# A change to a kernel

A Trainium2 kernel in raw Bass. Each change is traced through the code before it is run; then its result is given, and at the end why.

## The inputs

The reference program's inputs, by name, type and shape:

~~~text
x: float32 [3125, 128]
src: int32 [53125]
dst: int32 [53125]
edge_type_8: int32 [53125]
edge_weight: float32 [53125]
L1_gnn_W1: float32 [128, 256]
L1_gnn_asrc1: float32 [4, 64]
L1_gnn_adst1: float32 [4, 64]
L1_gnn_b1: float32 [64]
L1_gnn_g1: float32 [64]
L1_gnn_be1: float32 [64]
L1_gnn_W2: float32 [64, 256]
L1_gnn_asrc2: float32 [4, 64]
L1_gnn_adst2: float32 [4, 64]
L1_gnn_b2: float32 [64]
L1_gnn_g2: float32 [64]
L1_gnn_be2: float32 [64]
L1_gnn_Wo: float32 [64, 128]
L1_gnn_bo: float32 [128]
L2_gnn_W: float32 [8, 128, 128]
L2_gnn_W0: float32 [128, 128]
L3_gnn_Wq: float32 [128, 128]
L3_gnn_Wk: float32 [128, 128]
L3_gnn_Wv: float32 [128, 128]
L3_gnn_Wo: float32 [128, 128]
L3_gnn_bo: float32 [128]
L3_gnn_W1: float32 [128, 256]
L3_gnn_b1: float32 [256]
L3_gnn_W2: float32 [256, 128]
L3_gnn_b2: float32 [128]
L3_gnn_bn1_g: float32 [128]
L3_gnn_bn1_b: float32 [128]
L3_gnn_bn2_g: float32 [128]
L3_gnn_bn2_b: float32 [128]
~~~

## The kernel

This version passes the check below. Parts that the changes do not touch are left out, as marked.

~~~python
from contextlib import ExitStack, contextmanager
import numpy as np
import concourse.bass as bass
import concourse.mybir as mybir
P = 128
N = 3125
E = 53125
D = 128
NB = -(-N // P)
NP = NB * P
TAIL = N - (NB - 1) * P
CH = -(-E // P)
# ... lines 13 to 16 left out
SLOTS = -(-(-(-E // P) + NB + 1) // (G * Q)) * G * Q
GROUPS = SLOTS // G
ITERS = GROUPS // Q
BINS = NB + 1
SRC, REL, DST, WGT = range(4)
NF = 4
HOPS, ALPHA = 10, 0.1
HEADS, HID = 4, 64
NREL = 8
XH, DH = 8, 16
# ... lines 27 to 30 left out
CAP = 17
CAP_TAIL = 7
TILES = (NB - 1) * CAP + CAP_TAIL
RUN = 63
HALO = 64
AHEAD_COLS = CH + HALO
SHIFTS = [1 << k for k in range(6)]
CODE, KEEP, NEXT = range(3)
assert TILES < SLOTS and RUN < HALO and sum(SHIFTS) < HALO
f32 = mybir.dt.float32
f16 = mybir.dt.float16
bf16 = mybir.dt.bfloat16
i32 = mybir.dt.int32
# ... lines 44 to 48 left out
AX = mybir.AxisListType.X
# ... lines 50 to 72 left out
        self.nc, self.ctx, self.dram = nc, ctx, dram
        self.sems = []
    def sem(self, name):
        self.sems.append(self.nc.alloc_semaphore(name=name))
        return self.sems[-1]
# ... lines 78 to 81 left out
    def sb(self, ctx, name, shape, dt=f32):
        return ctx.enter_context(self.nc.sbuf_tensor(name, shape, dt))
    def banks(self, ctx, name, n, shape=(P, 512)):
        return [ctx.enter_context(self.nc.psum_tensor(f"{name}{i}", list(shape), f32)) for i in range(n)]
def chained(eng, sem, start=0):
    count = [start]
    def then(ins):
        count[0] = count[0] + 1
        ins.then_inc(sem, 1)
        eng.wait_ge(sem, count[0])
    return then
def edge_views(c):
    flat = c.x[:, :, :].rearrange("p b f -> p (b f)")
    wide, at = SLOT_PARTS * P * NF, SLOT_PARTS * P * NF + 2 * SLOTS
    c.by_slot = flat[0:CK, 0:wide].rearrange("p (k e) -> p k e", k=SLOT_PARTS)
    c.rel_image, c.wgt_image = flat[:, wide:wide + SLOTS].bitcast(i32), flat[:, wide + SLOTS:at]
    c.dst16 = flat[0:CK, at:at + SLOT_PARTS * P // 2].bitcast(f16).rearrange("p (k e) -> p k e", k=SLOT_PARTS)
def field(by_slot, f):
    return by_slot.rearrange("s k (e f) -> s k e f", f=NF)[:, :, :, f]
def order_edges(c):
    nc, d = c.nc, c.dram
    c.ident = c.sb(c.ctx, "ident", [P, P])
    c.iota_row = c.sb(c.ctx, "iota_row", [P, P])
    c.ones = c.sb(c.ctx, "ones", [P, P])
# ... lines 106 to 113 left out
    chunks = edges[0:P * CH, :].rearrange("(a e) f -> a e f", e=CH)
    blank_of = edges.rearrange("(p o e) f -> p o (e f)", p=P, o=3)
    BLANK = (P * CH + P) // P // 3 * NF
    LAST = P - 32
    W = AHEAD_COLS
    with ExitStack() as ctx:
        src_i, dst_i, typ_i, bin_i = (c.sb(ctx, f"ord_{n}", [P, W], i32) for n in ("src", "dst", "typ", "bin"))
        wgt_f = c.sb(ctx, "ord_wgt", [P, W + 1])
        change, loop, gone = (c.sb(ctx, f"ord_{n}", [P, W], f16) for n in ("change", "loop", "gone"))
        before, code, next_type, scaled_src, scaled_bin, scaled_type, plain_dst = (
            c.sb(ctx, f"ord_{n}", [P, W]) for n in ("before", "code", "next_type", "scaled_src", "scaled_bin", "scaled_type", "plain_dst"))
        bin16 = c.sb(ctx, "ord_bin16", [P, CH], f16)
# ... lines 126 to 132 stand in the diff
        below, upto = (c.sb(ctx, f"ord_{n}", [BINS, SLOT_PARTS, CK]) for n in ("below", "upto"))
        earlier, chunk_at, chunk_to = c.sb(ctx, "ord_earlier", [P, P]), c.sb(ctx, "ord_chunk_at", [64, 2]), c.sb(ctx, "ord_chunk_to", [64, 2], i32)
        slot_at, first, remaining = (c.sb(ctx, f"ord_{n}", [CK, SLOT_PARTS]) for n in ("slot_at", "first", "remaining"))
        start = c.sb(ctx, "ord_start", [CK, SLOT_PARTS], i32)
        filled = c.sb(ctx, "ord_filled", [CK, SLOT_PARTS, P])
        code_i, high_i, type_i = (c.sb(ctx, f"ord_{n}", [CK, SLOT_PARTS, P], i32) for n in ("code_i", "high_i", "type_i"))
        rise, run = c.sb(ctx, "ord_rise", [P, CH]), c.sb(ctx, "ord_run", [P, CH])
        ends, ends_row, least = c.sb(ctx, "ord_ends", [P, 3]), c.sb(ctx, "ord_ends_row", [1, 3, P]), c.sb(ctx, "ord_least", [1, 4])
        w1, vectors = c.sb(ctx, "ord_w1", [D, F + 2 * HEADS]), c.sb(ctx, "ord_vectors", [D, 2, F])
# ... lines 142 to 153 stand in the diff
                queue.dma_start(tile[odd * 64:odd * 64 + n, 0:W], bass.AP(flat.tensor, flat.offset + odd * CH, [[2 * CH, n], [1, W]])).then_inc(loaded, 16)
            queue.dma_start(tile[FULL:FULL + 1, 0:REST], flat[FULL * CH:E].rearrange("(p j) -> p j", p=1)).then_inc(loaded, 16)
        with every_engine(nc) as block:
            @block.sync
            def _(sp):
                sp.wait_ge(cleared, 4)
                load(sp, dst_i, "dst", dst_loaded)
# ... lines 161 to 167 left out
            def _(act):
# ... lines 169 to 183 left out
                nc.scalar.copy(rows[:, :, WGT], wgt_f[:, 0:W]).then_inc(rows_copied, 1)
                nc.scalar.copy(rows[:, :, NEXT], wgt_f[:, 1:W + 1]).then_inc(rows_copied, 1)
            @block.gpsimd
            def _(pool):
                p = nc.gpsimd
                p.iota(dst_i[LAST:P, :], [[1, W]], base=NP - REST, channel_multiplier=0).then_inc(cleared, 1)
# ... lines 190 to 192 left out
                p.memset(earlier[:, :], 1.0).then_inc(made, 1)
                p.memset(c.ident[:, :], 0.0).then_inc(made, 1)
                p.memset(c.ones[:, :], 1.0).then_inc(made, 1)
                p.iota(c.iota_row[:, :], [[1, P]], base=0, channel_multiplier=0, allow_small_or_imprecise_dtypes=True).then_inc(made, 1)
# ... lines 197 to 203 stand in the diff
                                    base=0, pattern=[[0 if odd else 1, 2], [1, 64]], channel_multiplier=-1).then_inc(const, 1)
                pool.wait_ge(const, 2)
                p.affine_select(out=c.ident[:, :], in_=c.ident[:, :], compare_op=ALU.not_equal, fill=1.0,
                                base=0, pattern=[[-1, P]], channel_multiplier=1).then_inc(const, 1)
                then = chained(pool, code_step)
                pool.wait_ge(scaled, 2)
                then(p.tensor_tensor(code[:, :], scaled_src[:, :], plain_dst[:, :], ALU.add))
                pool.wait_ge(scaled, 3)
# ... lines 212 to 217 stand in the diff
                p.iota(slot_at[:, :], [[CK * P, SLOT_PARTS]], base=0, channel_multiplier=P, allow_small_or_imprecise_dtypes=True).then_inc(const, 1)
                pool.wait_ge(blanked, 16)
                pool.wait_ge(chunks_known, 1)
                pool.wait_ge(closed, 1)
                pool.nop(nofuse=True)
                for odd in range(2):
                    p.indirect_dma_start(chunks, bass.IndirectOffsetOnAxis(ap=chunk_to[:, odd:odd + 1], axis=1),
                                         rows[odd * 64:(odd + 1) * 64, 0:CH, :].rearrange("p j f -> p (j f)"), None).then_inc(written, 16)
                    pool.wait_ge(written, 16 * (odd + 1))
                pool.wait_ge(starts, 1)
# ... lines 228 to 248 stand in the diff
                    last = nc.tensor.transpose(ps[4][0:1, k * P:(k + 1) * P], ends[:, k:k + 1], c.ident[:, :])
                last.then_inc(ends_turned, 1)
            @block.vector
            def _(dve):
# ... lines 253 to 261 left out
                v.tensor_scalar(bin_i[:, :], dst_i[:, :], 7, None, ALU.arith_shift_right).then_inc(split, 1)
                then(v.tensor_tensor(change[:, 0:W - 1], dst_i[:, 1:W], dst_i[:, 0:W - 1], ALU.not_equal))
                dve.wait_ge(src_loaded, 48)
                then(v.tensor_tensor(loop[:, :], src_i[:, :], dst_i[:, :], ALU.is_equal))
                then(v.scalar_tensor_tensor(gone[:, 1:W - 1], change[:, 0:W - 2], 0.0, loop[:, 1:W - 1], ALU.is_equal, ALU.mult))
                then(v.tensor_tensor(gone[:, 1:W - 1], gone[:, 1:W - 1], change[:, 1:W - 1], ALU.mult))
                then(v.memset(gone[:, CH:CH + 1], 0.0))
                then(v.tensor_tensor_scan(before[:, :], gone[:, :], gone[:, :], 0.0, ALU.add, ALU.max))
                dve.nop().then_inc(removed, 1)
# ... lines 271 to 281 stand in the diff
                for shift in SHIFTS:
                    reach -= shift
                    n = max(reach, CH)
                    then(v.tensor_scalar(moves[:, 0:n], keep[:, shift:shift + n], shift, None, ALU.bitwise_and))
                    then(v.copy_predicated(rows[:, 0:n, :], moves[:, 0:n].rearrange("p (j o) -> p j o", o=1).to_broadcast([P, n, NF]), rows[:, shift:shift + n, :]))
# ... lines 287 to 308 stand in the diff
                then(last)
                then(v.tensor_tensor(run[:, :], dst_i[:, 0:CH], dst_i[:, RUN:RUN + CH], ALU.is_equal))
                v.tensor_reduce(ends[:, 1:2], run[:, :], AX, ALU.max).then_inc(ends_known, 1)
# ... lines 312 to 318 left out
                dve.wait_ge(ends_turned, 1)
                then(v.tensor_copy(ends_row[:, :, :], ps[4][0:1, 0:3 * P].rearrange("p (t e) -> p t e", t=3)))
                then(v.tensor_reduce(least[:, 0:1], ends_row[:, 0, :], AX, ALU.min))
                then(v.tensor_scalar(c.uneven[:, :], least[:, 0:1], 0.0, None, ALU.is_lt))
                then(v.tensor_reduce(least[:, 1:2], ends_row[:, 1, :], AX, ALU.max))
                then(v.tensor_tensor(c.uneven[:, :], c.uneven[:, :], least[:, 1:2], ALU.max))
# ... lines 325 to 331 stand in the diff
                then(v.tensor_tensor(c.uneven[:, :], c.uneven[:, :], crowded[0:1, 0:1], ALU.max))
# ... lines 333 to 348 stand in the diff
    c.block_table = nc.dram_tensor("block_table", [1, SLOTS], i32).ap()
    with ExitStack() as ctx:
        c.bin_f = c.sb(ctx, "bin_f", [P, CH])
        c.rows = c.sb(ctx, "rows", [P, CH, NF])
        c.tot, c.pref, c.all_tot, c.slots, c.cum = (c.sb(ctx, n, [P, BINS]) for n in ("tot", "pref", "all_tot", "slots", "cum"))
        count_bins(c)
        place_by_counting(c)
def count_bins(c):
    nc, dram = c.nc, c.dram
    with ExitStack() as ctx:
        src_i, dst_i, typ_i, bin_i = (c.sb(ctx, n, [P, CH], i32) for n in ("src_i", "dst_i", "typ_i", "bin_i"))
        wgt_f, beyond = c.sb(ctx, "wgt_f", [P, CH]), c.sb(ctx, "beyond", [P, CH])
        in_bin = c.sb(ctx, "in_bin", [P, BINS, CH])
        before = c.sb(ctx, "before", [P, P])
        ones = c.sb(ctx, "ones_bins", [P, BINS])
# ... lines 364 to 368 left out
        ps = c.banks(ctx, "bin_ps", 3)
        cleared, loaded, consts, step, totals, sums, blocks, blocks_turned, row_known, listed = (
# ... lines 371 to 376 left out
        with every_engine(nc) as block:
            @block.gpsimd
            def _(pool):
# ... lines 380 to 383 left out
                nc.gpsimd.affine_select(out=before[:, :], in_=before[:, :], compare_op=ALU.is_gt, fill=0.0,
                                        base=0, pattern=[[1, P]], channel_multiplier=-1).then_inc(consts, 1)
# ... lines 386 to 451 left out
    nc, places, rows, bin_f = c.nc, c.places, c.rows, c.bin_f
# ... lines 453 to 457 left out
        rank, eq, scan, ones = (c.sb(ctx, n, [P, CH]) for n in ("rank", "eq", "scan", "ones_ch"))
        place = c.sb(ctx, "place", [P, CH], i32)
        empty = c.sb(ctx, "empty", [P, SLOTS, NF])
        base = c.sb(ctx, "base", [P, BINS])
# ... lines 462 to 528 left out
    nc, places = c.nc, c.places
    PAD = Q * G
    c.src, c.rel = (c.sb(ctx, f"{name}_{n}", [P, SLOTS + PAD], i32) for n in ("src", "rel"))
    c.dst, c.wgt = (c.sb(ctx, f"{name}_{n}", [P, SLOTS + PAD]) for n in ("dst", "wgt"))
    c.block_of_slot = c.sb(ctx, f"{name}_block_of_slot", [1, SLOTS + PAD], i32)
    with ExitStack() as tctx:
        by_slot = c.sb(tctx, f"{name}_by_slot", [CK, 4, P * NF])
        ps = c.banks(tctx, f"{name}_turn_ps", NF)
# ... lines 537 to 560 left out
def gather_program(c, pool, table, cols, stage, buf, staged, gathered, buffer_free, n0=0):
# ... lines 562 to 565 left out
        pool.nop(nofuse=True)
# ... lines 567 to 586 left out
    _, blocks = c.nc.values_load_multi_w_load_instructions(
        c.block_of_slot[0:1, ds(n * G, G)], engines=(engine,), min_val=0, max_val=NB - 1,
        skip_runtime_bounds_check_because="binning clamps them to NB - 1")
    return blocks
DVE, PE = mybir.EngineType.DVE, mybir.EngineType.PE
# ... lines 592 to 599 left out
    for _ in range(3):
# ... lines 601 to 666 left out
JW = VARIANTS * P
JH = JW // 2
HALF = -(-CAP // 2)
# ... lines 670 to 676 stand in the diff
ROW_TILES = SLOTS + 2
SPAN = P + 128
F = HEADS * HID
SLOT_PARTS = 4
CK = SLOTS // SLOT_PARTS
assert CK <= P and CK * SLOT_PARTS == SLOTS
assert FIELDS * VARIANTS == NB and RUN * 2 ** (BITS * (FIELDS - 1)) < 2 ** 24
def tiles_of(b):
    return range(b * CAP, b * CAP + (CAP if b < NB - 1 else CAP_TAIL))
def width(b):
    return P if b < NB - 1 else TAIL
def count_edges(c, counts):
# ... lines 689 to 691 left out
    with ExitStack() as ctx:
        src_i, dst = c.sb(ctx, "cnt_src", [P, SLOTS], i32), c.sb(ctx, "cnt_dst", [P, SLOTS])
        next16, cut16 = c.sb(ctx, "cnt_next16", [CK, SLOT_PARTS, P], f16), c.sb(ctx, "cnt_cut16", [CK, SLOT_PARTS, P], bf16)
        after, cut = c.sb(ctx, "cnt_after", [1, EDGE0 + 2 * P], f16), c.sb(ctx, "cnt_cut", [1, EDGE0 + 2 * P], bf16)
        column, unit, minus_unit = (c.sb(ctx, f"cnt_{n}", [P, SLOTS]) for n in ("column", "unit", "minus_unit"))
# ... lines 697 to 706 left out
        upto, degree_of = c.sb(ctx, "cnt_upto", [P, P]), c.sb(ctx, "cnt_degree", [P, NB])
        last_f, last_at = c.sb(ctx, "cnt_last_f", [P, NB]), c.sb(ctx, "cnt_last_at", [P, NB], i32)
        own_code = c.sb(ctx, "cnt_own_code", [P, NB], i32)
        ps = [ctx.enter_context(nc.psum_tensor(f"cnt_ps{i}", [P, 1024], f32)) for i in range(2)]
# ... lines 711 to 713 left out
        step, made, known, src_hot, dve_hot, act_hot, apart_known, used, as_int, digits, unpacked, degrees, totalled, checked = (
# ... lines 715 to 735 left out
        with every_engine(nc) as block:
            @block.gpsimd
            def _(pool):
                nc.gpsimd.iota(iota_s[:, :, :], [[1, P], [0, HALF]], base=0, channel_multiplier=0,
                               allow_small_or_imprecise_dtypes=True).then_inc(made, 1)
                nc.gpsimd.iota(iota_c[:, :], [[1, JW]], base=0, channel_multiplier=0,
                               allow_small_or_imprecise_dtypes=True).then_inc(made, 1)
                nc.gpsimd.memset(one[:, :], 1.0).then_inc(made, 1)
# ... lines 744 to 752 stand in the diff
                nc.gpsimd.memset(upto[:, :], 1.0).then_inc(consts, 1)
                pool.wait_ge(consts, 3)
# ... lines 755 to 762 stand in the diff
                        nc.gpsimd.memset(x[:, NB - 1, :], 0.0).then_inc(x_zeroed, 1)
# ... lines 764 to 770 stand in the diff
                sp.dma_start(row[EDGE0:EDGE0 + SLOTS * P].rearrange("(k s e) -> s k e", k=SLOT_PARTS, e=P), c.dst16).then_inc(rowed, 16)
                sp.dma_start(row[0:EDGE0].rearrange("(p e) -> p e", p=1), after[:, 0:EDGE0]).then_inc(rowed, 16)
                sp.dma_start(row[EDGE0 + SLOTS * P:].rearrange("(p e) -> p e", p=1), after[:, :]).then_inc(rowed, 16)
                sp.wait_ge(copied, 2)
                sp.dma_start(c.src_image, src_i[:, :]).then_inc(imaged, 16)
                sp.dma_start(c.dst_image, dst[:, :]).then_inc(imaged, 16)
# ... lines 777 to 780 left out
                sp.dma_start(next16[:, :, :], row[EDGE0 + 1:EDGE0 + 1 + SLOTS * P].rearrange("(k s e) -> s k e", k=SLOT_PARTS, e=P)).then_inc(following, 16)
                sp.wait_ge(cut_known, 1)
                sp.dma_start(cuts[EDGE0:EDGE0 + SLOTS * P].rearrange("(k s e) -> s k e", k=SLOT_PARTS, e=P), cut16[:, :, :]).then_inc(cut_rowed, 16)
# ... lines 784 to 840 left out
            def _(pe):
# ... lines 842 to 855 left out
                for b in range(NB):
# ... lines 857 to 860 left out
                    bank, ks = ps[b % 2], list(tiles_of(b))
# ... lines 862 to 881 left out
            def _(dve):
# ... lines 883 to 928 left out
                def own_edges(i):
                    lo, hi = LOTS[i][0], LOTS[i][-1] + 1
                    dve.wait_ge(own_landed[i], 16 * len(LOTS[i]))
                    keep = c.own_rows[:, lo:hi, KEEP].bitcast(i32)
# ... lines 933 to 936 left out
                    for b in LOTS[i]:
                        at = counts[:, b, b * P:b * P + width(b)]
                        last = v.scalar_tensor_tensor(at, c.ident[:, 0:width(b)], c.own_has[:, b:b + 1], at, ALU.mult, ALU.add, saturate=False)
                    then(last)
                for b in range(NB):
# ... lines 942 to 948 stand in the diff
                        g, at = group_of[k]
                        if at == 0:
# ... lines 951 to 973 left out
CHUNK = NB // 5
def propagate_dense(c, counts):
    nc = c.nc
    B = WIDE
    STEPS = (NB - 1) // B
    with ExitStack() as ctx:
# ... lines 980 to 984 left out
        first, cut_first = c.sb(ctx, "first", [P, 2, CHUNK, D]), c.sb(ctx, "cut_first", [P, CHUNK, D])
        s_new, own, cut = (cut_first[:, i, :] for i in range(3))
        norm_tiles = NormTiles(c, ctx, "hop_norm")
        ps = c.banks(ctx, "hop_ps", B + 1)
        step, summed, split, normed, scaled, widened, pool_widened, tail_widened = (
# ... lines 990 to 993 left out
        def column(b):
            return counts[:, :, b * P:b * P + (P if b < NB - 1 else TAIL_WIDE)]
        with every_engine(nc) as block:
            @block.tensor
            def _(pe):
                def product(b, bank, old, r0, at):
                    pe.wait_ge(split, r0 + NB + b - B + 1)
                    if bank == B:
                        columns = wide_tail
                    else:
                        columns = wide[bank]
# ... lines 1005 to 1044 left out
            def _(act):
                nc.scalar.copy(wide[0][:, :, :], column(0)).then_inc(widened, 1)
                act.wait_ge(normed, 1)
                for n, (lo, hi) in enumerate(chunks):
# ... lines 1049 to 1053 left out
                    if n + 1 < B - 1:
                        nc.scalar.copy(wide[n + 1][:, :, :], column(n + 1)).then_inc(widened, 1)
                for r in range(HOPS):
                    for b in range(0 if r else B, NB - 1):
                        if b % B < B - 1:
                            act.wait_ge(summed, last_use(r, b))
# ... lines 1060 to 1065 stand in the diff
                    for b in range(B - 1 if r else 2 * B - 1, NB - 1, B):
                        pool.wait_ge(summed, last_use(r, b))
                        nc.gpsimd.tensor_copy(wide[B - 1][:, :, :], column(b)).then_inc(pool_widened, 1)
            @block.vector
            def _(dve):
# ... lines 1071 to 1073 left out
                v.memset(own, 0.0).then_inc(normed, 1)
# ... lines 1075 to 1089 left out
                def update(b, bank, new, r0, m):
# ... lines 1091 to 1093 left out
                    at = parts[new][0:m, b, :] if isinstance(b, int) else parts[new][0:m, ds(b, 1), :].rearrange("p o f -> p (o f)")
# ... lines 1095 to 1114 left out
                for b in range(NB):
                    m, bank = width(b), b % B if b < NB - 1 else B
# ... lines 1117 to 1125 left out
def propagate_by_edges(c):
    nc = c.nc
    table = nc.dram_tensor("hop_table", [NP, D], f32).ap()
    with ExitStack() as ctx:
# ... lines 1130 to 1132 left out
        rows = c.sb(ctx, "rows_hop", [P, Q, G, D])
# ... lines 1134 to 1136 left out
        ps = c.banks(ctx, "hopedge_ps", Q)
        staged, hot, summed, added, step, scaled, tabled = (
            c.sem(f"hopedge_{n}") for n in ("staged", "hot", "summed", "added", "step", "scaled", "tabled"))
        gathered = [c.sem(f"hopedge_gathered{q}") for q in range(Q)]
# ... lines 1141 to 1209 left out
        ps = c.banks(ctx, "degedge_ps", 1)[0]
# ... lines 1211 to 1243 left out
    c.src_image, c.rel_in_slots = (nc.dram_tensor(f"{n}_image", [P, SLOTS], i32).ap() for n in ("src", "rel"))
    c.dst_image, c.wgt_in_slots = (nc.dram_tensor(f"{n}_image", [P, SLOTS], f32).ap() for n in ("dst", "wgt"))
# ... lines 1246 to 1278 left out
HOT_BLOCKS = 2
FW = F + HEADS
RW = FW + HEADS
# ... lines 1282 to 1288 stand in the diff
        self.stats = c.sb(ctx, f"{name}_stats", [P, m, 6])
        self.both = c.sb(ctx, f"{name}_both", [P, m, 2])
        self.var, self.tmp = (c.sb(ctx, f"{name}_{n}", [P, m]) for n in ("var", "tmp"))
# ... lines 1292 to 1310 left out
        last = v.bn_stats(t.stats[:, i, :], at(b))
    then(last)
    for i in range(m):
        last = v.bn_aggr(t.both[:, i, :], t.stats[:, i, :])
# ... lines 1315 to 1318 left out
        last = v.tensor_scalar(at(b), at(b), t.both[:, i, 0:1], root[:, i:i + 1], ALU.subtract, ALU.mult)
# ... lines 1320 to 1322 left out
        def sb(name, shape, dt=f32):
            return c.sb(ctx, f"t_{name}", shape, dt)
        M = HEADS * CAP
        self.src, self.rel = (sb(n, [P, SLOTS], i32) for n in ("src", "rel"))
        self.dst, self.wgt, self.last = (sb(n, [P, SLOTS]) for n in ("dst", "wgt", "last"))
        self.node = sb("node", [P, 1])
        self.rows = sb("rows", [P, RING_BLOCKS * CAP, RW])
# ... lines 1330 to 1364 left out
        self.sums = sb("sums", [P, len(SETS) * 6 + 16])
# ... lines 1366 to 1414 left out
        for i, blocks in enumerate(SETS):
# ... lines 1416 to 1435 left out
        c, t, blocks = self.c, self.t, SETS[i]
# ... lines 1437 to 1467 left out
        then = chained(dve, self.step)
# ... lines 1469 to 1476 left out
        last, dst = t.last[:, 0:TILES], t.dst[:, 0:TILES]
# ... lines 1478 to 1487 left out
        then = chained(dve, self.late_step)
# ... lines 1489 to 1513 left out
        c, t, blocks = self.c, self.t, SETS[i]
# ... lines 1515 to 1526 left out
        c, t, blocks = self.c, self.t, SETS[i]
# ... lines 1528 to 1547 left out
    def dve_mix(self, dve, blocks):
        pass
    def dve(self, dve, layer, i):
        dve.wait_ge(self.out, SETS[i][-1] + 1)
        then = chained(dve, self.step, 4 * i)
        parts_of_scores(self.c, then, self.t, SETS[i]).then_inc(self.known, 1)
        dve.wait_ge(self.known, i + 1)
class IntoRelations:
# ... lines 1556 to 1559 left out
        self.turned, self.copied, self.done, self.added, self.normed, self.step, self.x_turned, self.x_copied, self.x_done, self.x_out = (
            c.sem(f"into_rel_{n}") for n in ("turned", "copied", "products", "added", "normed", "step", "x_turned", "x_copied", "x_products", "x_out"))
# ... lines 1562 to 1565 left out
        c, t, blocks = self.c, self.t, SETS[i]
# ... lines 1567 to 1590 left out
    def pe_last(self, pe):
        c, t, blocks = self.c, self.t, SETS[-1]
        n, k0 = len(blocks), 3 * blocks[0]
        self.pe_turn(pe, len(SETS) - 1)
        for j in range(n):
            columns = t.turned_all[:, j * P:(j + 1) * P]
# ... lines 1597 to 1610 left out
        c, t, blocks = self.c, self.t, SETS[-1]
# ... lines 1612 to 1615 left out
        rows = self.table.rearrange("(r n) f -> n r f", r=NREL)
# ... lines 1617 to 1627 left out
    def dve_last(self, dve):
        t, blocks = self.t, SETS[-1]
        for j, b in enumerate(blocks):
            dve.wait_ge(self.tabled[b % STAGES], 16 * (b // STAGES))
            dve.wait_ge(self.x_done, 3 * blocks[0] + 2 * j + 2)
            self.c.nc.vector.tensor_copy(t.stage[:, b % STAGES, 4 * D:NREL * D], t.pr[1][:, 0:4 * D]).then_inc(self.x_out_dve, 1)
    def mix(self, dve, b):
        c, t, v = self.c, self.t, self.c.nc.vector
        then = chained(dve, self.mix_step, b * NREL)
        total = t.own[:, b, 0:D]
        for r in range(NREL):
            last = v.scalar_tensor_tensor(total, t.stage[:, b % STAGES, r * D:(r + 1) * D], t.own_rel[:, r, b:b + 1], total, ALU.mult, ALU.add)
            then(last)
# ... lines 1641 to 1648 stand in the diff
        c, t, blocks = self.c, self.t, SETS[i]
        pe.wait_ge(self.normed, i + 1)
        pe.wait_ge(self.added, self.early)
# ... lines 1652 to 1664 left out
    def act_late(self, act, i, blocks):
# ... lines 1666 to 1672 left out
        rows = self.table.rearrange("(r n) f -> n r f", r=NREL)
        for b in blocks:
# ... lines 1675 to 1683 left out
            act.dma_start(rows[b * P:(b + 1) * P, :, :], t.stage[:, b % STAGES, :].rearrange("p (r f) -> p r f", r=NREL)).then_inc(self.tabled[b % STAGES], 16)
    def dve(self, dve, layer, i):
        c, t, blocks, v = self.c, self.t, SETS[i], self.c.nc.vector
# ... lines 1687 to 1691 left out
        then = chained(dve, self.step, NORM_STEPS * i)
        norm_set(c, then, t.norm, blocks, lambda b: c.x[:, b, :]).then_inc(self.normed, 1)
        dve.wait_ge(self.normed, i + 1)
LATE = {}
# ... lines 1696 to 1702 stand in the diff
    n = len(tiles_of(b))
    return [range(lo, min(lo + 3, n)) for lo in range(0, n, 3)]
TRIPLES = [sum(len(triples_of(n)) for n in range(b)) for b in range(NB + 1)]
def arrived(b):
    return 16 * sum(len(tiles_of(n)) for n in range(b % RING_BLOCKS, b + 1, RING_BLOCKS))
# ... lines 1708 to 1724 left out
        last = v.tensor_tensor(t.onehot[:, hot_at(ks[lo]):hot_at(ks[lo]) + m, :], t.iota.rearrange("p (o d) -> p o d", o=1).to_broadcast([P, m, P]),
                               t.dst[:, ks[lo]:ks[lo] + m].rearrange("p (j o) -> p j o", o=1).to_broadcast([P, m, P]), ALU.is_equal)
    return last
class TurnedHots:
    def __init__(self, c, name):
        self.wide, self.apart_made, self.turned_made, self.looked = (c.sem(f"{name}_{n}") for n in ("wide", "apart", "turned", "looked"))
    def sp(self, sp, row, earlier=None, enter=None):
# ... lines 1732 to 1736 left out
        for b in range(NB):
# ... lines 1738 to 1741 left out
            at, n = EDGE0 + b * CAP * P, len(tiles_of(b)) * P
# ... lines 1743 to 1754 left out
class Layer(TurnedHots):
    def __init__(self, c, t, number, table, tabled, known, after):
        self.c, self.t, self.table, self.after = c, t, table, after
# ... lines 1758 to 1764 left out
        self.gathered = [c.sem(f"{name}_gathered{q}") for q in range(RING_BLOCKS)]
# ... lines 1766 to 1780 left out
    def act(self, act):
        c, t = self.c, self.t
        def own_weight(b):
# ... lines 1784 to 1790 left out
            for h in range(HEADS):
                at = t.own[:, b, h * HID:(h + 1) * HID]
# ... lines 1793 to 1900 left out
    def dve(self, dve, enter=None):
        c, t, v = self.c, self.t, self.c.nc.vector
        then = chained(dve, self.step)
# ... lines 1904 to 1935 left out
        def messages(b):
            dve.wait_ge(self.exped, b + 1)
            for tiles in triples_of(b):
                if b == NB - 1 and tiles[0] + 3 >= len(tiles_of(b)):
                    at_nodes(b - 1)
                at, m = slot(b * CAP) + tiles[0], len(tiles)
# ... lines 1942 to 1962 left out
        def norm(i):
            blocks = SETS[i]
            at = t.hidden[:, blocks[0]:blocks[-1] + 1, 0:HID]
# ... lines 1966 to 1971 left out
        for b in range(NB - 2):
# ... lines 1973 to 1983 left out
            if b - 1 in SET_DONE:
                self.after.dve(dve, self, SET_DONE[b - 1])
            if b == 1 and enter is not None:
# ... lines 1987 to 1994 stand in the diff
            close(x)
            make_hots(z)
# ... lines 1997 to 1999 left out
        if not self.after.closes_early:
# ... lines 2001 to 2035 left out
        c, t, blocks = self.c, self.t, SETS[i]
# ... lines 2037 to 2056 left out
        c, t, blocks = self.c, self.t, SETS[i]
# ... lines 2058 to 2090 left out
        c, t, blocks, v = self.c, self.t, SETS[i], self.c.nc.vector
# ... lines 2092 to 2094 left out
        then = chained(dve, self.own_step, self.own_steps)
# ... lines 2096 to 2101 left out
        then = chained(dve, self.step, 3 * i)
# ... lines 2103 to 2116 left out
        self.c, self.t, self.table, self.before, self.after = c, t, table, before, after
        self.tabled = before.tabled
        self.step, self.hot, self.summed, self.freed, self.normed = (c.sem(f"relations_{n}") for n in ("step", "hot", "summed", "freed", "normed"))
        self.gathered = [c.sem(f"relations_gathered{q}") for q in range(RING_BLOCKS)]
# ... lines 2121 to 2156 left out
        then = chained(dve, self.step)
# ... lines 2158 to 2193 left out
        c, t, blocks = self.c, self.t, SETS[i]
# ... lines 2195 to 2220 left out
        c, t, blocks, v = self.c, self.t, SETS[i], self.c.nc.vector
# ... lines 2222 to 2241 left out
        at = 2 * NP
# ... lines 2243 to 2264 left out
        for g, blocks in list(enumerate(CHUNKS))[:3] + [(5, CHUNKS[5]), (6, CHUNKS[6])] + list(enumerate(CHUNKS))[3:5]:
# ... lines 2266 to 2306 left out
        for g, blocks in enumerate(CHUNKS):
# ... lines 2308 to 2312 left out
        for g, blocks in enumerate(CHUNKS):
# ... lines 2314 to 2334 left out
        then = chained(dve, self.step)
# ... lines 2336 to 2394 left out
        self.c, self.t, self.table, self.before, self.after = c, t, table, before, after
# ... lines 2396 to 2548 left out
def layers_by_blocks(c, y):
    nc = c.nc
    tables = [nc.dram_tensor(f"gat_table{i + 1}", [NP, FW], f32).ap() for i in range(2)]
# ... lines 2552 to 2668 left out
def attend(c, name, source, k, w_in, asrc_in, adst_in, bias_in, g_in, b_in, hidden):
    nc = c.nc
    F = HEADS * HID
# ... lines 2672 to 2821 left out
def attention_sums(c, name, h_table, acc, es_node, ed_max, es_edge):
    nc = c.nc
    F = HEADS * HID
# ... lines 2825 to 3314 left out
~~~

## The check

Each version is built for the chip and then run in the instruction-level simulator with its race detector on. The run must end, and the outputs must be finite and agree with the reference within bounds. A version can fail by a data race, a semaphore race, a deadlock, NaN or inf, wrong values, a read of memory that it has not written, or a refusal by the build. The simulator fills memory that was never written with NaN and refuses most reads of bytes that still belong to an earlier tile. The race detector takes semaphore waits and drains, with what follows from them, as order. Queue order serves between TensorE's matmuls and transposes, except in the row-tile case below; on another engine it does not order a compute instruction's write after an earlier compute instruction's read, whatever the distance. It also counts as data races, when nothing orders them, two engines on one PSUM bank and 32-partition quadrant, reads included; two matmuls from different row tiles of one tiling mode into one bank and quadrant; and two Pool instructions in which different Q7 cores both read or both write the same 16 partitions, the cores being counted from each operand's start partition. A wait on an engine's compute instruction covers its earlier compute instructions. Most reads of SBUF or PSUM bytes last written under another tensor's name are refused, padding included.

## Change 1, to the kernel above

~~~diff
--- before.py
+++ after.py
@@ -126,7 +126,8 @@
         rows = c.sb(ctx, "ord_rows", [P, W, NF])
         blank = c.sb(ctx, "ord_blank", [P, BLANK])
         in_bin = c.sb(ctx, "ord_in_bin", [P, BINS, CH], f16)
-        tot, caps, over = (c.sb(ctx, f"ord_{n}", [P, BINS]) for n in ("tot", "caps", "over"))
+        caps, over = (c.sb(ctx, f"ord_{n}", [P, BINS]) for n in ("caps", "over"))
+        pick, spread_tot = c.sb(ctx, "ord_pick", [P, BINS, BINS], f16), c.sb(ctx, "ord_spread_tot", [BINS, BINS])
         all_tot, bin_end = c.sb(ctx, "ord_all_tot", [P, NB]), c.sb(ctx, "ord_bin_end", [P, NB])
         crowded = c.sb(ctx, "ord_crowded", [P, 1])
         column = c.sb(ctx, "ord_column", [BINS, 2])
@@ -142,12 +143,13 @@
         ps = c.banks(ctx, "ord_ps", 5)
         moves = ctx.enter_context(nc.psum_tensor("ord_moves", [P, W], i32))
         (cleared, made, const, dst_loaded, src_loaded, typ_loaded, wgt_loaded, weights, step, blank_known, blanked, gone_known, coded, code_step,
-         rows_copied, removed, chunk_sums, chunks_known, closed, written, totals, sums, columns, places, starts, gathered, ends_known, ends_turned,
+         rows_copied, removed, chunk_sums, chunks_known, closed, written, totals, sums, columns, places, starts, binned, spread_known, ends_known, ends_turned,
          prepared, imaged, split, scaled) = (
             c.sem(f"ord_{n}") for n in ("cleared", "made", "const", "dst_loaded", "src_loaded", "typ_loaded", "wgt_loaded", "weights", "step",
                                         "blank_known", "blanked", "gone_known", "coded", "code_step", "rows_copied", "removed", "chunk_sums",
-                                        "chunks_known", "closed", "written", "totals", "sums", "columns", "places", "starts", "gathered",
+                                        "chunks_known", "closed", "written", "totals", "sums", "columns", "places", "starts", "binned", "spread_known",
                                         "ends_known", "ends_turned", "prepared", "imaged", "split", "scaled"))
+        gathered = [c.sem(f"ord_gathered{h}") for h in range(2)]
         def load(queue, tile, name, loaded):
             flat = d[name]
             for odd, n in ((0, 64), (1, 63)):
@@ -197,7 +199,8 @@
                 p.memset(below[:, :, :], 1.0).then_inc(made, 1)
                 p.memset(upto[:, :, :], 1.0).then_inc(made, 1)
                 p.iota(chunk_at[:, :], [[CH, 2]], base=0, channel_multiplier=2 * CH, allow_small_or_imprecise_dtypes=True).then_inc(made, 1)
-                pool.wait_ge(made, 7)
+                p.memset(pick[:, :, :], 0.0).then_inc(made, 1)
+                pool.wait_ge(made, 8)
                 for odd in range(2):
                     half = earlier[odd * 64:(odd + 1) * 64, :].rearrange("p (o c) -> p o c", o=2)
                     p.affine_select(out=half, in_=half, compare_op=ALU.is_gt, fill=0.0,
@@ -212,6 +215,8 @@
                 then(p.tensor_tensor(code[:, :], scaled_bin[:, :], code[:, :], ALU.add))
                 pool.wait_ge(scaled, 4)
                 p.tensor_tensor(rows[:, :, CODE], scaled_type[:, :], code[:, :], ALU.add).then_inc(coded, 1)
+                p.affine_select(out=pick[:, :, :], in_=pick[:, :, :], compare_op=ALU.not_equal, fill=1.0,
+                                base=0, pattern=[[1, BINS], [-1, BINS]], channel_multiplier=0).then_inc(const, 1)
                 for tile, base in ((below, -CAP), (upto, 0)):
                     p.affine_select(out=tile[:, :, :], in_=tile[:, :, :], compare_op=ALU.is_ge, fill=0.0,
                                     base=base, pattern=[[CK, SLOT_PARTS], [1, CK]], channel_multiplier=-CAP).then_inc(const, 1)
@@ -228,21 +233,25 @@
                 pool.nop(nofuse=True)
                 for k in range(SLOT_PARTS):
                     p.indirect_dma_start(c.by_slot[:, k, :], None, windows,
-                                         bass.IndirectOffsetOnAxis(ap=start[0:CK, k:k + 1], axis=1)).then_inc(gathered, 16)
+                                         bass.IndirectOffsetOnAxis(ap=start[0:CK, k:k + 1], axis=1)).then_inc(gathered[k // 2], 16)
             @block.tensor
             def _(pe):
-                pe.wait_ge(const, 6)
+                pe.wait_ge(const, 2)
                 pe.wait_ge(removed, 1)
                 for odd in range(2):
                     nc.tensor.matmul(ps[4][0:64, odd:odd + 1], earlier[:, odd * 64:(odd + 1) * 64], before[:, CH - 1:CH], start=True, stop=True).then_inc(chunk_sums, 1)
-                pe.wait_ge(totals, 1)
-                nc.tensor.matmul(ps[0][0:BINS, 0:1], tot[:, :], c.ones[:, 0:1], start=True, stop=True).then_inc(sums, 1)
-                nc.tensor.matmul(ps[1][:, 0:BINS], c.ones[:, :], tot[:, :], start=True, stop=True).then_inc(sums, 1)
-                pe.wait_ge(columns, 2)
-                for bank, tile, i in ((ps[2], below, 1), (ps[3], upto, 0)):
+                pe.wait_ge(const, 7)
+                for b in range(BINS):
+                    pe.wait_ge(binned, b + 1)
+                    last = nc.tensor.matmul(ps[0][0:BINS, 0:CH], pick[:, b, :], in_bin[:, b, :], start=(b == 0), stop=(b == BINS - 1))
+                last.then_inc(totals, 1)
+                for n, (bank, tile, i) in enumerate(((ps[2], below, 1), (ps[3], upto, 0))):
+                    pe.wait_ge(columns, 2)
                     for k in range(SLOT_PARTS):
                         last = nc.tensor.matmul(bank[0:CK, k:k + 1], tile[:, k, :], column[:, i:i + 1], start=(k == 0), stop=(k == SLOT_PARTS - 1))
                     last.then_inc(places, 1)
+                pe.wait_ge(spread_known, 1)
+                nc.tensor.matmul(ps[1][:, 0:BINS], c.ones[0:BINS, :], spread_tot[:, :], start=True, stop=True).then_inc(sums, 1)
                 pe.wait_ge(ends_known, 1)
                 pe.wait_ge(chunks_known, 1)
                 for k in range(3):
@@ -271,11 +280,11 @@
                 v.tensor_copy(ends[:, 2:3], before[:, W - 1:W])
                 dve.wait_ge(typ_loaded, 48)
                 then(v.scalar_tensor_tensor(next_type[:, 0:W - 1], typ_i[:, 1:W], 1.0, gone[:, 1:W], ALU.add, ALU.mult))
-                dve.wait_ge(chunk_sums, 2)
-                v.scalar_tensor_tensor(chunk_to[:, :], ps[4][0:64, 0:2], -1.0, chunk_at[:, :], ALU.mult, ALU.add).then_inc(chunks_known, 1)
                 then(v.scalar_tensor_tensor(before[:, :], gone[:, :], 0.0, before[:, :], ALU.is_equal, ALU.mult))
                 keep = rows[:, :, KEEP].bitcast(i32)
                 then(v.scalar_tensor_tensor(keep, next_type[:, :], float(1 << len(SHIFTS)), before[:, :], ALU.mult, ALU.add))
+                dve.wait_ge(chunk_sums, 2)
+                v.scalar_tensor_tensor(chunk_to[:, :], ps[4][0:64, 0:2], -1.0, chunk_at[:, :], ALU.mult, ALU.add).then_inc(chunks_known, 1)
                 dve.wait_ge(rows_copied, 2)
                 dve.wait_ge(coded, 1)
                 reach = W - 1
@@ -287,22 +296,19 @@
                 dve.nop().then_inc(closed, 1)
                 then(v.scalar_tensor_tensor(bin16[:, :], gone[:, 0:CH], 64.0, bin_i[:, 0:CH], ALU.mult, ALU.add))
                 for b in range(BINS):
-                    last = v.tensor_scalar(in_bin[:, b, :], bin16[:, :], float(b), None, ALU.is_equal)
-                then(last)
-                n = CH
-                while n % 2 == 0:
-                    n //= 2
-                    then(v.tensor_tensor(in_bin[:, :, 0:n], in_bin[:, :, 0:n], in_bin[:, :, n:2 * n], ALU.add))
-                v.tensor_reduce(tot[:, :], in_bin[:, :, 0:n], AX, ALU.add).then_inc(totals, 1)
-                dve.wait_ge(sums, 1)
-                v.tensor_copy(column[:, 0:1], ps[0][0:BINS, 0:1]).then_inc(columns, 1)
-                v.tensor_scalar(column[:, 1:2], ps[0][0:BINS, 0:1], -float(CAP * P), None, ALU.add).then_inc(columns, 1)
+                    v.tensor_scalar(in_bin[:, b, :], bin16[:, :], float(b), None, ALU.is_equal).then_inc(binned, 1)
+                dve.wait_ge(const, 7)
+                dve.wait_ge(totals, 1)
+                v.tensor_reduce(column[:, 0:1], ps[0][0:BINS, 0:CH], AX, ALU.add).then_inc(columns, 1)
+                dve.wait_ge(columns, 1)
+                v.tensor_scalar(column[:, 1:2], column[:, 0:1], -float(CAP * P), None, ALU.add).then_inc(columns, 1)
+                v.tensor_scalar(spread_tot[:, :], c.ident[0:BINS, 0:BINS], column[:, 0:1], None, ALU.mult).then_inc(spread_known, 1)
+                dve.wait_ge(places, 1)
+                then(v.tensor_tensor(first[:, :], slot_at[:, :], ps[2][0:CK, 0:SLOT_PARTS], ALU.add))
+                v.tensor_scalar(start[:, :], first[:, :], float(P * CH), None, ALU.min).then_inc(starts, 1)
                 then(v.tensor_tensor(rise[:, :], dst_i[:, 1:CH + 1], dst_i[:, 0:CH], ALU.subtract))
                 v.tensor_reduce(ends[:, 0:1], rise[:, :], AX, ALU.min)
-                dve.wait_ge(const, 6)
                 dve.wait_ge(places, 2)
-                then(v.tensor_tensor(first[:, :], slot_at[:, :], ps[2][0:CK, 0:SLOT_PARTS], ALU.add))
-                v.tensor_scalar(start[:, :], first[:, :], float(P * CH), None, ALU.min).then_inc(starts, 1)
                 then(v.scalar_tensor_tensor(remaining[:, :], first[:, :], -1.0, ps[3][0:CK, 0:SLOT_PARTS], ALU.mult, ALU.add))
                 for k in range(SLOT_PARTS):
                     last = v.tensor_scalar(filled[:, k, :], c.iota_row[0:CK, :], remaining[:, k:k + 1], None, ALU.is_lt)
@@ -325,7 +331,7 @@
                 then(v.tensor_reduce(least[:, 2:3], ends_row[:, 2, :], AX, ALU.max))
                 then(v.tensor_scalar(least[:, 3:4], least[:, 2:3], float(sum(SHIFTS)), None, ALU.is_gt))
                 then(v.tensor_tensor(c.uneven[:, :], c.uneven[:, :], least[:, 3:4], ALU.max))
-                dve.wait_ge(sums, 2)
+                dve.wait_ge(sums, 1)
                 then(v.scalar_tensor_tensor(over[:, :], caps[:, :], -float(P), ps[1][:, 0:BINS], ALU.mult, ALU.add))
                 then(v.tensor_reduce(crowded[:, :], over[:, 0:NB], AX, ALU.max))
                 then(v.tensor_scalar(crowded[:, :], crowded[:, :], 0.0, None, ALU.is_gt))
@@ -333,16 +339,19 @@
                 then(v.tensor_copy(all_tot[:, :], ps[1][:, 0:NB]))
                 then(v.tensor_tensor_scan(bin_end[:, :], all_tot[:, :], all_tot[:, :], 0.0, ALU.add, ALU.max))
                 then(v.scalar_tensor_tensor(c.bin_start[:, :], bin_end[:, :], -1.0, all_tot[:, :], ALU.add, ALU.subtract))
-                dve.wait_ge(gathered, SLOT_PARTS * 16)
-                src, rel, dst = (field(c.by_slot, f) for f in (SRC, REL, DST))
-                then(v.tensor_copy(code_i[:, :, :], field(c.by_slot, CODE)))
-                v.tensor_scalar(type_i[:, :, :], code_i[:, :, :], 19, None, ALU.arith_shift_right)
-                then(v.tensor_scalar(high_i[:, :, :], code_i[:, :, :], 7, None, ALU.arith_shift_right))
-                v.scalar_tensor_tensor(rel, type_i[:, :, :], float(NP - 4096), high_i[:, :, :], ALU.mult, ALU.add)
-                v.scalar_tensor_tensor(src, type_i[:, :, :], -4096.0, high_i[:, :, :], ALU.mult, ALU.add)
-                then(v.scalar_tensor_tensor(dst, high_i[:, :, :], -float(P), code_i[:, :, :], ALU.mult, ALU.add))
-                then(v.scalar_tensor_tensor(dst, dst, 1.0, filled[:, :, :], ALU.add, ALU.mult))
-                then(v.tensor_scalar(c.dst16, dst, -1.0, None, ALU.add))
+                src, rel, dst, made_of = (field(c.by_slot, f) for f in (SRC, REL, DST, CODE))
+                for h in range(2):
+                    k = slice(2 * h, 2 * h + 2)
+                    dve.wait_ge(gathered[h], 32)
+                    then(v.tensor_copy(code_i[:, k, :], made_of[:, k, :]))
+                    v.tensor_scalar(type_i[:, k, :], code_i[:, k, :], 19, None, ALU.arith_shift_right)
+                    then(v.tensor_scalar(high_i[:, k, :], code_i[:, k, :], 7, None, ALU.arith_shift_right))
+                    v.scalar_tensor_tensor(rel[:, k, :], type_i[:, k, :], float(NP - 4096), high_i[:, k, :], ALU.mult, ALU.add)
+                    v.scalar_tensor_tensor(src[:, k, :], type_i[:, k, :], -4096.0, high_i[:, k, :], ALU.mult, ALU.add)
+                    then(v.scalar_tensor_tensor(dst[:, k, :], high_i[:, k, :], -float(P), code_i[:, k, :], ALU.mult, ALU.add))
+                    then(v.scalar_tensor_tensor(dst[:, k, :], dst[:, k, :], 1.0, filled[:, k, :], ALU.add, ALU.mult))
+                    v.tensor_scalar(c.dst16[:, k, :], dst[:, k, :], -1.0, None, ALU.add)
+                dve.nop()
 def bin_edges(c):
     nc = c.nc
     c.places = nc.dram_tensor("places", [SLOTS * P, NF], f32).ap()
@@ -670,7 +679,7 @@
 RING = 6
 BY_ACT = (3, 9, 15)
 CUTS_IN = 3
-LOTS = [range(0, 7), range(7, 15), range(15, 22), range(22, NB)]
+LOTS = [range(0, 6), range(6, 12), range(12, 18), range(18, 23), range(23, NB)]
 LOT_AT = {blocks[-1] + 2: i for i, blocks in enumerate(LOTS[:-1])}
 EDGE0 = 65
 EVEN_TILES = NB * CAP
@@ -744,9 +753,9 @@
                 nc.gpsimd.memset(counts[:, :, N:], 0.0)
                 nc.gpsimd.memset(after[:, :], -3.0).then_inc(consts, 1)
                 nc.gpsimd.memset(cut[:, :], -BIG).then_inc(consts, 1)
-                def fetch_own(i):
+                def fetch_own(i, blocks):
                     pool.wait_ge(located, i + 1)
-                    for b in LOTS[i]:
+                    for b in blocks:
                         nc.gpsimd.indirect_dma_start(c.own_rows[:, b, :], None, c.edges,
                                                      bass.IndirectOffsetOnAxis(ap=last_at[:, b:b + 1], axis=0)).then_inc(own_landed[i], 16)
                 pool.wait_ge(consts, 2)
@@ -755,8 +764,11 @@
                 nc.gpsimd.affine_select(out=upto[:, :], in_=upto[:, :], compare_op=ALU.is_ge, fill=0.0,
                                         base=0, pattern=[[1, P]], channel_multiplier=-1).then_inc(consts, 1)
                 for b in range(NB):
-                    if b in LOT_AT:
-                        fetch_own(LOT_AT[b])
+                    for at, i in LOT_AT.items():
+                        if at < b and LOTS[i][2 * (b - at - 1):2 * (b - at)]:
+                            fetch_own(i, LOTS[i][2 * (b - at - 1):2 * (b - at)])
+                    if b == NB - 1:
+                        fetch_own(len(LOTS) - 2, LOTS[-2][0:3])
                     if b == CUTS_IN:
                         pool.wait_ge(cut_known, 1)
                         pool.wait_ge(rowed, 48)
@@ -764,7 +776,8 @@
                     pool.wait_ge(digits, 2 * b + 2)
                     nc.gpsimd.tensor_copy(target(b, 3), digit(b, 3), saturate=False).then_inc(unpacked, 1)
                     nc.gpsimd.tensor_copy(target(b, 4), digit(b, 4), saturate=False).then_inc(unpacked, 1)
-                fetch_own(len(LOTS) - 1)
+                fetch_own(len(LOTS) - 2, LOTS[-2][3:])
+                fetch_own(len(LOTS) - 1, LOTS[-1])
             @block.sync
             def _(sp):
                 sp.wait_ge(consts, 2)
@@ -942,7 +955,7 @@
                     if b in LOT_AT:
                         degrees_of(LOT_AT[b])
                     for n, k in enumerate(tiles_of(b)):
-                        if b in LOT_AT and n == HALF:
+                        if b in LOT_AT and n == min(HALF, len(tiles_of(b)) - 1):
                             locate(LOT_AT[b])
                             if LOT_AT[b]:
                                 own_edges(LOT_AT[b] - 1)
@@ -1060,6 +1073,7 @@
                             nc.scalar.copy(wide[b % B][:, :, :], column(b)).then_inc(widened, 1)
             @block.gpsimd
             def _(pool):
+                pool.wait_ge(normed, 1)
                 nc.gpsimd.tensor_copy(wide[B - 1][:, :, :], column(B - 1)).then_inc(pool_widened, 1)
                 nc.gpsimd.tensor_copy(wide_tail[:, :, :], column(NB - 1)).then_inc(tail_widened, 1)
                 for r in range(HOPS):
@@ -1282,7 +1296,7 @@
 SETS = [range(b, b + 4) for b in range(0, 20, 4)] + [range(20, 22), range(22, 25)]
 SET_DONE = {blocks[-1]: i for i, blocks in enumerate(SETS)}
 assert [b for blocks in SETS for b in blocks] == list(range(NB))
-STAGES = 6
+STAGES = 7
 class NormTiles:
     def __init__(self, c, ctx, name):
         m = max(len(blocks) for blocks in SETS)
@@ -1641,8 +1655,9 @@
         dve.nop().then_inc(self.mixed, 1)
     def dve_mix(self, dve, blocks):
         for b in blocks:
-            dve.wait_ge(self.x_out, 3 * b + 3)
-            self.mix(dve, b)
+            if b < MIXED_EARLY:
+                dve.wait_ge(self.x_out, 3 * b + 3)
+                self.mix(dve, b)
     def own_products_out(self):
         return self.x_out, 3 * SETS[-1][0] + 2 * len(SETS[-1])
     def pe_turn(self, pe, i):
@@ -1696,7 +1711,7 @@
 for _i, _blocks in enumerate(SETS):
     for _lo in range(0, len(_blocks), 2):
         LATE.setdefault(min(_blocks[-1] + 2 + _lo // 2, NB) if _blocks[-1] < NB - 4 else (NB - 1 if _blocks[-1] < NB - 1 else NB), []).append((_i, _blocks[_lo:_lo + 2]))
-MIXED_EARLY = 1 + max(b for at, lots in LATE.items() if at < NB - 2 for _, blocks in lots for b in blocks)
+MIXED_EARLY = NB - STAGES
 REL_PARTS = [(0, 4), (4, NREL), (NREL, NREL + 1)]
 NORM_STEPS = 12
 def triples_of(b):
@@ -1987,8 +2002,6 @@
                 enter.dve_late(dve)
             for _, blocks in LATE.get(b - 1, []):
                 self.after.dve_mix(dve, blocks)
-        for _, blocks in LATE.get(NB - 3, []):
-            self.after.dve_mix(dve, blocks)
         x, y, z = NB - 3, NB - 2, NB - 1
         at_nodes(x)
         if self.after.closes_early:
~~~

### Trace

1. The hunks in order.
   - Tiles: `tot` goes. `pick` [P,26,26] f16 and `spread_tot` [26,26] f32 come.
   - Semaphores: `gathered` becomes a list of two. `binned` and `spread_known` are new.
   - Pool: `memset(pick)` is added, the wait becomes `made` 8, and one `affine_select` on `pick` counts on `const`.
   - Pool gathers: they increment `gathered[k // 2]`.
   - PE: the first wait drops to `const` 2. There are 26 accumulating matmuls into `ps[0]`, `places` follow `columns`, and `ps[1]` is formed last.
   - DVE head: the `chunk_sums` wait and the `chunk_to` write move below two operations.
   - DVE middle: the fold is replaced by `binned`, and `first`/`start` come earlier.
   - DVE tail: `sums` 1, and decoding in halves with no wait on the last operation.
   - `count_edges`: five LOTS, fetches in pieces, `locate` at `min(HALF, len - 1)`.
   - Hop: Pool waits on `normed` 1.
   - `STAGES` 7, `dve_mix` filtered, `MIXED_EARLY = NB - STAGES`, one late mix loop removed.

2. Shapes of the new product. NB = 25, BINS = 26, CH = ceil(53125/128) = 416. The output `ps[0][0:BINS, 0:CH]` is 416 fp32 columns, 1664 bytes, inside one 2 KiB bank. Both operands are f16 in SBUF with K = 128 and M = 26. `start` is true for b = 0 only and `stop` for b = 25. The PSUM page of the Trainium skill says the first matmul clears the bits and later ones accumulate, so row b gets only bin b, since `pick` is 1 where b = m. The `affine_select` value is b - m, and `not_equal` with fill 1.0 gives exactly that. The row sum is then the bin total.

3. Do the counts on `made` and `const` fit? `made`: `earlier`, `ident`, `ones`, `iota_row`, `below`, `upto`, `chunk_at` make 7, and `pick` makes 8. `const`: `earlier` 1 and 2, `ident` 3, `pick` 4, `below` and `upto` 5 and 6, `slot_at` 7. PE's `wait_ge(const, 2)` covers both halves of `earlier`. Its `wait_ge(const, 7)` covers `pick`, `below` and `upto`. `ones` and `chunk_at` were waited on by Pool at `made` 8 before `const` 1, so DVE's later read of `chunk_at` after `chunk_sums` 2 is ordered through PE.

4. Can the new waits form a cycle? Pool reaches `const` 7 after `scaled` 4 and before it waits for `blanked`, `chunks_known` or `closed`. PE issues the chunk matmuls before it waits for `const` 7. DVE waits for `chunk_sums` 2, which needs only `const` 2 and `removed` 1. DVE's `totals` needs the 26 `binned` increments it has already issued. `places` needs `columns` 2, issued just before. `sums` needs `spread_known`, also issued earlier. The printed waits close no circle.

5. The moved wait: who touches `before`? PE, after `pe.wait_ge(removed, 1)`, runs `nc.tensor.matmul(ps[4][0:64, odd:odd + 1], earlier[...], before[:, CH - 1:CH], ...)` twice, so it reads column 415 of `before` on all 128 partitions. DVE issues `dve.nop().then_inc(removed, 1)`, copies `before[:, W - 1:W]`, waits for `typ_loaded` 48, and computes `next_type`. Then comes `then(v.scalar_tensor_tensor(before[:, :], gone[:, :], 0.0, before[:, :], ALU.is_equal, ALU.mult))`, which writes all W = 480 columns, 415 among them.

6. Does anything make that write follow the PE reads? In the old order `dve.wait_ge(chunk_sums, 2)` stood directly above the write. In the new order it stands after the write to `before` and after the `keep` operation. Between `removed` and the write DVE waits on `typ_loaded`, which a load queue increments, and on its own `step` through `then`. Neither carries anything from PE. Lines 271 to 281 stand wholly in the diff, so no hidden wait lies between. The overview page of the Trainium skill says engines run in parallel and synchronize only through semaphores. The two accesses are a read by PE and a write by DVE of the same SBUF bytes with no order.

7. Does the value matter as well? The write zeroes `before` wherever `gone` is nonzero. If the write landed first, a chunk whose column 415 is gone would lose its count of removed edges, and `chunk_to` would shift. That depends on timing. The race itself does not: no schedule contains an ordering edge.

8. The other new accesses in this block. `column[:, 0:1]` is reread after `columns` 1, and `spread_tot` reads `ident` after `const` 7. DVE reads `ps[2]` at `places` 1 while PE writes `ps[3]`, a different bank. The halves wait for 32 on separate semaphores, two gathers each, so each wait needs both. The last `dst16` operations rely on the block's end, whose code is left out.

9. LOTS. `LOT_AT` = {7:0, 13:1, 19:2, 24:3}. Lot 0 is fetched at b = 8, 9, 10 in pairs, lot 1 at 14, 15, 16, and lot 2 at 20, 21, 22. Lot 3 (18 to 22) has three fetches at b = 24 and the rest after the loop, then lot 4. Each block comes once. At b = 24 there are 7 tiles, so `locate` falls at n = 6 rather than 9, which it would never reach. Pool's wait there needs DVE in b = 24; the deciding lines of `locate` are left out.

10. The extra stage adds 8 * 128 * 4 = 4096 bytes per partition in `t.stage`, and `pick` adds 1352 in another scope; neither total can be formed. With `MIXED_EARLY` 18 the blocks 18 to 24 fit seven stages. The code that mixes them is left out. The `normed` 1 wait in the hop is met by `v.memset(own, 0.0)`.

11. Weighing. The unordered pair on `before` is certain on every schedule and sits in the first block. The unseen parts (space, late mixing, `locate`) are only possible troubles. The forecast is that the race detector reports PE's read of `before[:, CH - 1:CH]` against DVE's write of `before[:, :]`.

Verdict before the run: it fails with a data race (chance of passing: 4 in 100).

### Result

The version failed with a data race.

~~~text
RaceCondition: Single-core race (core 0)
WRITE(ord_before) without proper synchronization with prior op READ(ord_before) which is PE instruction #2, but this WRITE is only synchronized with PE instructions through #0.
Prior Instruction I-153 :  PE Matmult out=[dt.float32@ord_ps4_set+1:[[512, 64], [1, 1]]] in=[dt.float32@ord_before_set+415:[[480, 128], [1, 1]], dt.float32@ord_earlier_set+64:[[128, 128], [1, 64]]] start_tensor_calc=True stop_tensor_calc=True tile_size=(128, 64) tile_position=(0, 0)  update:S[ord_chunk_sums]++1
Current Instruction I-254 : DVE TensorScalarPtr wait:S[ord_step]>=9 out=[dt.float32@ord_before_set:[[480, 128], [1, 480]]] in=[dt.float16@ord_gone_set:[[480, 128], [1, 480]], 0, dt.float32@ord_before_set:[[480, 128], [1, 480]]] op0=AluOpType.is_equal reverse0=False op1=AluOpType.mult reverse1=False apply_transpose=False is_tensor_scalar_addr=False is_scalar_tensor_tensor=True is_tensor_tensor_scan=False negate_second_output=False  update:S[ord_step]++1
~~~

## Trying a fix

Steps 5 and 6 found it: PE #2 is the `odd` = 1 matmul reading `ord_before` at 415, I-254 the DVE write of 480 columns. `dve.wait_ge(chunk_sums, 2)` must stand above that write; `chunk_to` may stay where the change put it.

~~~diff
--- before.py
+++ after.py
@@ -281,8 +281,8 @@
                 dve.wait_ge(typ_loaded, 48)
                 then(v.scalar_tensor_tensor(next_type[:, 0:W - 1], typ_i[:, 1:W], 1.0, gone[:, 1:W], ALU.add, ALU.mult))
+                dve.wait_ge(chunk_sums, 2)
                 then(v.scalar_tensor_tensor(before[:, :], gone[:, :], 0.0, before[:, :], ALU.is_equal, ALU.mult))
                 keep = rows[:, :, KEEP].bitcast(i32)
                 then(v.scalar_tensor_tensor(keep, next_type[:, :], float(1 << len(SHIFTS)), before[:, :], ALU.mult, ALU.add))
-                dve.wait_ge(chunk_sums, 2)
                 v.scalar_tensor_tensor(chunk_to[:, :], ps[4][0:64, 0:2], -1.0, chunk_at[:, :], ALU.mult, ALU.add).then_inc(chunks_known, 1)
                 dve.wait_ge(rows_copied, 2)
~~~

Both matmuls finish before `chunk_sums` reaches 2, so the write to `before` follows both reads, and the later `chunk_to` is covered by the same wait. No count changes, and PE needs only `const` 2 and `removed` 1 first, so no cycle arises. The remaining risk is a fault that this race hid: the last `dst16` write at the block's end, the total space, or the late mixing with seven stages, whose code is partly left out. Chance of passing: 85 in 100.

The patched version passed the check.

The run confirms that the moved wait orders the write to `before` after both reads, and that nothing hidden fails this check; the patched version was not run on a chip. The patch cures the fault. It gives up the overlap of the masking write and the `keep` operation with PE's matmuls, while `chunk_to` stays late. Moving the `chunk_to` write up together with its wait would also do, but takes back that reordering.

## Why change 1 failed

The rule, from the Trainium skill's overview, is that engines run in parallel and only semaphores order them. Before the change, the wait on `chunk_sums` guarded DVE's read of `ps[4]` and, less visibly, its write in place to an operand of the same matmuls.

A chip could be harmed: were the write to land first, column 415 would be zero wherever `gone` is set, and `chunk_to` would be wrong. Whether timing ever brings that about is not run.

The trace in hindsight. The forecast was right. Steps 5 and 6 decided it, and step 7 gives the value at stake correctly. One detail of step 6 is wrong: in the old order the wait did not stand directly above the write to `before`, because the write to `chunk_to` stood between them. The order that the wait gave is the same, so the forecast does not turn on it. Steps 8, 9 and 10 rest partly on left-out lines: the block's end after the `dst16` operations, `locate`, the late mixing and the space totals. The patched version keeps all of those and passes, so under this check these doubts are settled; the chip is not run. No second fault showed.

To carry over. When a wait is moved down past other operations, check each operation that it passed for writes to any operand of the awaited instructions, as well as for reads or writes of their result. Where there is such an access, see whether another wait still orders it.
